# A change to a kernel

A Trainium2 kernel in raw Bass. Each change is traced through the code before it is run; then its result is given, and at the end why.

## The inputs

From the reference program:

~~~python
kernel_name = 'mk_adaln_d1_jaxref_r8_c30d81'
~~~

The reference program's inputs, by name, type and shape:

~~~text
L0_attn_hidden_states: float32 [16, 256, 256]
L0_attn_q_w: float32 [2048, 256]
L0_attn_q_b: float32 [2048]
L0_attn_k_w: float32 [2048, 256]
L0_attn_k_b: float32 [2048]
L0_attn_v_w: float32 [2048, 256]
L0_attn_v_b: float32 [2048]
L0_attn_a_w: float32 [16, 256]
L0_attn_a_b: float32 [16]
L0_attn_b_w: float32 [16, 256]
L0_attn_b_b: float32 [16]
L0_attn_og_w: float32 [2048, 256]
L0_attn_o_w: float32 [256, 2048]
L0_attn_o_b: float32 [256]
L0_ffn_gate_w: float32 [16, 256]
L0_ffn_w13: float32 [16, 352, 256]
L0_ffn_w2: float32 [16, 256, 176]
L0_ffn_sw13: float32 [704, 256]
L0_ffn_sw2: float32 [256, 352]
L0_c: float32 [16, 256]
L0_wmod: float32 [256, 1536]
~~~

## The kernel

This version passes the check below. Parts that the changes do not touch are left out, as marked.

~~~python
import concourse.bass as bass
from concourse import mybir
from contextlib import ExitStack
FP32 = mybir.dt.float32
F32R = mybir.dt.float32r
ALU = mybir.AluOpType
ACT = mybir.ActivationFunctionType
AX = mybir.AxisListType
P = 128
H = 256
KC = H // P
B = 16
L = 256
T = B * L
NT = T // P
ST = 512
TS = ST // P
NS = T // ST
BS = ST // L
NQ = 4
NH = 16
HG = 4
NG = NH // HG
CH = 64
E = 16
TOPK = 6
I = 176
IS = 2 * I
ER = P // E
ME = I // ER
MS = -(-IS // P)
NM = ME + MS
MW = 3 * H
LN_EPS = 1e-5
NORM_EPS2 = (1e-12 * float(P) ** 0.5) ** 2
SA, CA, GA, SB, CB, GB = range(6)
Q, K, V, G, O = range(5)
CHUNKS = ("turn", "beta", "zturn", "x1", "logits", "lturn", "wturn", "prep", "tile", "final")
NI = NQ * NG * 2
N = NI * TS
NU = NQ * NM * 2
def after(eng, sem, count):
    if count > 0:
        eng.wait_ge(sem, count)
def f32(ap):
    return ap.bitcast(FP32)
def heads(ap):
    return ap.rearrange("p (h d) -> p h d", d=P)
def supertile(i):
    return 2 * (i // (2 * NG)) + i % 2
def group(i):
    return (i % (2 * NG)) // 2
def plan():
    side = {(n, p): [] for n in range(N) for p in range(2)}
    late = {u: [] for u in range(NU)}
    def put(n, p, *task):
        side[n, p].append(task)
    def first_norm(s, *places):
        for at, task in zip(places, (("stats", "a", s), ("norm", "a", s), ("turn", "a", s, 0), ("turn", "a", s, 1),
                                     ("split", "a", s), ("beta", s), ("zturn", s), ("exp", s), ("one", s), ("log", s), ("soft", s),
                                     ("sum", s))):
            put(*at, *task)
    ROUTE = (("delta",), ("x1", 0), ("x1", 1), ("stats",), ("norm",), ("turn", 0), ("turn", 1), ("split",), ("logits",),
             ("lturn",), ("prob",), ("pick",), ("weigh",), ("wturn",))
    def route_task(s, kind, *part):
        return (kind, "f", s, *part) if kind in ("stats", "norm", "turn", "split") else (kind, s, *part)
# ... lines 67 to 101 left out
        for r, task in enumerate(ROUTE):
            late[2 + 28 * a + 2 * r].append(route_task(2 * (NQ - 1) + a, *task))
    for q in range(NQ):
        for a in range(2):
            for half in range(2):
                u = 2 * NM * (q + 1) + 1 + 2 * a + half
                if u < NU:
                    late[u].append(("final", q, a, half))
    return side, late
def build(nc, x, q_w, q_b, k_w, k_b, v_w, v_b, b_w, b_b, og_w, o_w, o_b, gate_w, w13, w2, sw13, sw2, c, wmod, out):
    ctx = ExitStack()
    with ctx:
        sb = lambda name, shape, dt=FP32: ctx.enter_context(nc.sbuf_tensor(name, shape, dt))
        bank = lambda name: ctx.enter_context(nc.psum_tensor(name, [P, 512], FP32))
        sem = lambda name: ctx.enter_context(nc.semaphore(name))
        dram = lambda name, shape: nc.dram_tensor(name, shape, FP32, kind="Internal").ap()
        ident_t = sb("ident", [P, P])
        ident = ident_t[:, :]
        mod = sb("mod", [P, 6 * KC, B])
        sign = sb("sign", [P, KC, B])
        ga_ob = sb("ga_ob", [P, KC, B])
        o_b_sb = sb("o_b_sb", [P, KC])
        b_b_sb = sb("b_b_sb", [P, NH])
        small_wt, silu_t = sb("small_wt", [P, KC, NH + E]), sb("silu_t", [P, KC, 2, B])
        small = sb("small", [P, 2, P])
        beta = sb("beta", [P, NT, NH])
        minus_half = sb("minus_half", [P, 2 * HG])
        primed = sb("primed", [P, 1])
        causal = sb("causal", [P, P])
        w_qkv = sb("w_qkv", [P, 2, 3, KC, 2, 512], F32R)
        w_gate, w_out = sb("w_gate", [P, KC, 2, 512], F32R), sb("w_out", [P, KC, 2, 512], F32R)
        h_t = sb("h_t", [P, 4, KC, 2, ST], F32R)
        bias = sb("bias", [P, 2, 3, HG * P])
        raw = [[sb(f"{n}_sb{b}", [P, HG * P]) for b in range(2)] for n in "qkv"]
        squares = sb("squares", [P, 2, HG * P])
        sumsq = [sb(f"sumsq{b}", [P, 2 * HG]) for b in range(2)]
        guarded = [sb(f"guarded{b}", [P, 2 * HG]) for b in range(2)]
        inv_norm = [sb(f"inv_norm{b}", [P, 2 * HG]) for b in range(2)]
        v_scale = [sb(f"v_scale{b}", [P, HG]) for b in range(2)]
        q_t, k_t = sb("q_t", [P, HG * P]), sb("k_t", [P, HG * P])
        scores = sb("scores", [P, HG * P])
        gate = sb("gate", [P, HG, ST])
        gated = [sb(f"gated{b}", [P, HG, P]) for b in range(2)]
        gated_hi, gated_lo = sb("gated_hi", [P, HG, ST], F32R), sb("gated_lo", [P, HG, ST], F32R)
        acc = sb("acc", [P, KC, 2 * ST])
        x_in, xn = sb("x_in", [P, TS, H]), sb("xn", [P, TS, H])
        stats, mean_var = sb("stats", [P, TS, 6]), sb("mean_var", [P, TS, 2])
        var_eps, rstd = sb("var_eps", [P, TS]), sb("rstd", [P, TS])
        h_f = sb("h_f", [P, KC, ST])
        z = sb("z", [P, TS * NH])
        soft = [sb(f"soft{j}", [P, TS * NH]) for j in range(3)]
        work = sb("work", [P, KC * ST])
        top, total = sb("top", [P, TS]), sb("total", [P, TS])
        prob_ext, rest = sb("prob_ext", [P, TS, E + 2]), sb("rest", [P, TS, E + 2])
        prob, picked = prob_ext[:, :, 0:E], sb("picked", [P, TS, E])
        largest = sb("largest", [P, TS, 8])
        nat = [sb(f"nat{b}", [P, 1024]) for b in range(2)]
        stage = [sb(f"stage{b}", [P, 2, 512], F32R) for b in range(2)]
        delta = work[:, :].rearrange("p (c n) -> p c n", c=KC)
        weights_t = h_f[0:E, 0, :]
        tiles_w = w_qkv[:, 0].rearrange("p k c s n -> p (k c s n)").rearrange("p (r s n) -> p r s n", r=4, s=2)
        x1_sb = w_qkv[:, 1].rearrange("p k c s n -> p (k c s n)")[:, 0:16 * H].rearrange("p (b t c) -> p b t c",
                                                                                       b=2, t=2 * TS)
        combine = [bias[:, b].rearrange("p k n -> p (k n)")[:, 0:2 * ST].rearrange("p (a n) -> p a n", a=2)
                   for b in range(2)]
        silu_g = [raw[Q][0], raw[K][0]]
        hid = [raw[V][0][:, :], squares[:, 0, :]]
        hid_hi, hid_lo = [w_gate[:, b, 0, :] for b in range(2)], [w_gate[:, b, 1, :] for b in range(2)]
        res = [r.rearrange("p (t c) -> p t c", c=H) for r in
               (q_t[:, :], k_t[:, :], gated[0][:, :, :].rearrange("p h n -> p (h n)"),
                gated[1][:, :, :].rearrange("p h n -> p (h n)"))]
        proj_ps = [bank("proj_ps0"), bank("proj_ps1")]
        qt_ps, kt_ps, s_ps, av_ps = bank("qt_ps"), bank("kt_ps"), bank("s_ps"), bank("av_ps")
        out_ps, misc = bank("out_ps"), bank("misc_ps")
        boot_ps = [qt_ps, kt_ps, s_ps, av_ps, qt_ps, kt_ps, s_ps, av_ps, av_ps, qt_ps]
        boot_before = [0, 0, 0, 0, 1, 2, 3, 4, 8, 0]
        late_wmod = [[work[:, 0:512], work[:, 512:1024]], [acc[:, 1, 0:512], acc[:, 1, 512:1024]]]
        y_ps = [[qt_ps, kt_ps], [s_ps, av_ps]]
        g_ps, u_ps = proj_ps[0], [proj_ps[1], out_ps]
        head_scr = dram("head_scr", (NG, 5, KC, P, 2 * 512))
        tile_scr = dram("tile_scr", (NM, P, 2, MW))
        h2_scr = dram("h2_scr", (NS, KC, P, 2 * ST))
        x1_scr = dram("x1_scr", (NS, P, TS, H))
        comb_scr = dram("comb_scr", (NS, E, ST))
        x_t = x.rearrange("b (a p) c -> (b a) p c", p=P)
        out_t = out.rearrange("b (a p) c -> (b a) p c", p=P)
        made = sem("constants_made")
        narrow_loaded, small_loaded = sem("narrow_loaded"), sem("small_loaded")
        wmod_loaded = [sem(f"wmod_loaded{j}") for j in range(2)]
        boot_loaded = [sem(f"boot_loaded{k}") for k in range(5)]
        c_ready, t_ready, t_copied = sem("m_silu"), sem("m_turned"), sem("m_copied")
        mod_ready, mod_copied, mod_turned, gained = sem("m_mod"), sem("m_mod_copied"), sem("m_mod_turned"), sem("m_gained")
        boot_turned, boot_hi, boot_lo, boot_stored = sem("boot_turned"), sem("boot_hi"), sem("boot_lo"), sem("boot_stored")
        w_loaded = [sem(f"w_loaded_{n}") for n in "qkvgo"]
        bias_loaded = [sem(f"bias_loaded{b}") for b in range(2)]
        projected = [sem(f"{n}_projected") for n in "qkv"]
        biased = [sem(f"{n}_biased") for n in "qkv"]
        gate_projected, gate_ready = sem("gate_projected"), sem("gate_ready")
        q_squared, k_squared, guard_done, inverted = (sem("q_squared"), sem("k_squared"),
                                                              sem("guard_done"), sem("inverted"))
        q_scaled, scale_done, v_scaled = sem("q_scaled"), sem("v_scale_done"), sem("v_scaled")
        q_turned, k_turned, qt_copied, kt_copied = sem("q_turned"), sem("k_turned"), sem("qt_copied"), sem("kt_copied")
        scored, masked, attended, gated_done = sem("scored"), sem("masked"), sem("attended"), sem("gated_done")
        gated_hi_done, gated_lo_done = sem("gated_hi_done"), sem("gated_lo_done")
        out_projected, added = sem("out_projected"), sem("added")
        x_loaded, stats_done, aggregated, eps_added, rstd_done = (sem("x_loaded"), sem("stats_done"), sem("aggregated"),
# ... lines 208 to 271 left out
        def _(sp):
            def load_x(kind, s):
                v = norm_at[kind, s]
                after(sp, xn_done, v)
                before = [t for t in norm_at if norm_at[t] == v - 1]
                if before and before[0][0] == "f":
                    sp.wait_ge(x1_stored, 16 * (before[0][1] + 1))
                sp.dma_start(x_in[:, :, :], x_t[s * TS:(s + 1) * TS].rearrange("t p c -> p t c")).then_inc(x_loaded, 16)
            def natural(kind, g):
                if kind == O:
                    return o_w[:, g * 512:(g + 1) * 512].rearrange("(c p) n -> p c n", p=P)
                return (q_w, k_w, v_w, og_w)[kind][g * 512:(g + 1) * 512, :].rearrange("(h p) n -> p h n", p=P)
            def load_nat(t):
# ... lines 285 to 287 left out
                else:
                    sp.wait_ge(nat_turned, u - 1)
                to, done = nat[u % 2], nat_loaded[u % 2]
                if t[0] == "prep":
                    _, g, kind = t
                    sp.dma_start(to[:, :].rearrange("p (h n) -> p h n", h=KC if kind == O else HG), natural(kind, g))\
                      .then_inc(done, 16)
                    return
                m = t[1]
                up = to[:, 0:2 * H].rearrange("p (j n) -> p j n", j=2)
                down = to[:, 2 * H:3 * H].rearrange("p (c n) -> p c n", c=KC)
                if m < ME:
                    for j in range(2):
# ... lines 301 to 333 left out
            def load_bias(gi):
                after(sp, biased[V], 8 * (gi - 1))
                for j, src in enumerate((q_b, k_b, v_b)):
                    sp.dma_start(bias[:, gi % 2, j, :],
                                 src[(gi % NG) * 512:(gi % NG + 1) * 512].rearrange("(a n) -> a n", a=1)
                                 .partition_broadcast(P).rearrange("p a n -> p (a n)")).then_inc(bias_loaded[gi % 2], 16)
            def store_stage(j, to):
                sp.wait_ge(stage_hi, j + 1)
                sp.wait_ge(stage_lo, j + 1)
                sp.dma_start(*to(f32(stage[j % 2][:, :, :]))).then_inc(stored[j % 2], 16)
            def stores(t):
                if t[0] == "prep":
# ... lines 346 to 369 left out
            def load_tile(w):
                m = w % NM
                after(sp, downed, 2 * (w - 4) + 2)
                sp.dma_start(f32(tiles_w[:, w % 4]), tile_scr[m]).then_inc(tile_loaded[w % 4], 16)
            def load_quarter(q):
                for a in range(2):
                    s = 2 * q + a
                    for h in range(KC):
                        j = stage_at["split", "f", s, h]
                        sp.wait_ge(stored[j % 2], stage_stored_by(j))
                    sp.wait_ge(comb_stored, 16 * (s + 1))
                    sp.dma_start(f32(h_t[:, s % 4]).rearrange("p c s n -> p c (s n)"),
                                 h2_scr[s].rearrange("c p n -> p c n")).then_inc(h2_loaded[q % 2], 16)
                    sp.dma_start(combine[q % 2][:, a, :], comb_scr[s].unsqueeze(1).broadcast_to([E, ER, ST]))\
                      .then_inc(comb_loaded[q % 2], 16)
            def load_x1(q):
                for a in range(2):
                    s = 2 * q + a
                    sp.wait_ge(x1_stored, 16 * (s + 1))
                    sp.dma_start(f32(x1_sb[:, q % 2, a * TS:(a + 1) * TS, :]), x1_scr[s]).then_inc(x1_loaded[q % 2], 16)
# ... lines 390 to 394 left out
            for h in range(KC):
                sp.dma_start(raw[Q][h][:, :], wmod_p[:, h, 0:512]).then_inc(wmod_loaded[0], 16)
            boot_nat = [nat[0][:, :], nat[1][:, :], gate[:, 0:2, :].rearrange("p a n -> p (a n)"),
                        gate[:, 2:4, :].rearrange("p a n -> p (a n)"), acc[:, 0, :]]
            for kind in range(5):
                sp.dma_start(boot_nat[kind].rearrange("p (h n) -> p h n", h=KC if kind == O else HG), natural(kind, 0))\
                  .then_inc(boot_loaded[kind], 16)
                if kind == V:
                    sp.dma_start(b_b_sb[:, :], b_b.rearrange("(a n) -> a n", a=1).partition_broadcast(P)
                                 .rearrange("p a n -> p (a n)")).then_inc(small_loaded, 16)
                    sp.dma_start(o_b_sb[:, :], o_b.rearrange("(c p) -> p c", p=P),
                                 allow_slow_non_contiguous=True).then_inc(small_loaded, 16)
                    load_bias(0)
            for j in range(2):
# ... lines 409 to 424 left out
            def prefetch(place):
                for t in coming.get(place, ()):
                    if t[0] == "x":
                        load_x(*t[1:])
                    else:
                        load_nat(t)
# ... lines 431 to 435 left out
            def boot_store(kind):
                src = w_qkv[:, 0, kind] if kind < 3 else (w_gate if kind == G else w_out)[:, :, :, :]
                sp.wait_ge(boot_hi, 2 * (kind + 1))
                sp.wait_ge(boot_lo, 2 * (kind + 1))
                sp.dma_start(head_scr[0, kind].rearrange("c p n -> p c n"), f32(src).rearrange("p c s n -> p c (s n)"))\
                  .then_inc(boot_stored, 16)
# ... lines 442 to 483 left out
                    sp.wait_ge(projected[V], N)
                    load_x1(0)
                if a == 0 and m == 10 and q + 1 < NQ:
                    after(sp, u_done, 2 * NM * q)
                    after(sp, hid_done, max(1, 2 * NM * q))
                    load_quarter(q + 1)
                    after(sp, summed_out, 4 * q)
                    load_x1(q + 1)
                if u == 0:
                    prefetch_late = [("f", 2 * (NQ - 1) + j) for j in range(2)]
                    load_x(*prefetch_late[0])
                for task in late[u]:
                    if task[0] == "norm" and task[2] == 2 * (NQ - 1):
                        load_x(*prefetch_late[1])
                    stores(task)
            for a in range(2):
                for half in range(2):
                    stores(("final", NQ - 1, a, half))
            for r in range(4):
                sp.wait_ge(res_stored[r], 16 * NQ)
        @block.gpsimd
        def _(pool):
            pool.memset(ident, 0.0)
            pool.memset(minus_half[:, :], -0.5)
            pool.memset(causal[:, :], 1.0)
            pool.memset(prob_ext[:, :, E:E + 2], 2.0).then_inc(made, 1)
            pool.wait_ge(made, 1)
            pool.affine_select(out=ident, in_=ident, compare_op=ALU.not_equal, fill=1.0, base=0,
                               pattern=[[-1, P]], channel_multiplier=1)
            pool.affine_select(out=causal[:, :], in_=causal[:, :], compare_op=ALU.is_ge, fill=0.0, base=0,
                               pattern=[[1, P]], channel_multiplier=-1).then_inc(made, 1)
            pool.wait_ge(made, 2)
            pool.memset(causal[0:CH, CH:P], 0.0).then_inc(made, 1)
            pool.wait_ge(made, 3)
            def do(task):
                if task[0] == "stats":
                    v = norm_at[task[1:3]]
                    pool.wait_ge(eps_added, v + 1)
                    after(pool, xn_done, v)
                    pool.tensor_tensor(rstd[:, :], var_eps[:, :], minus_half[:, 0:TS], ALU.pow).then_inc(rstd_done, 1)
                elif task[0] == "tile" and task[1] == NM - 2 and task[2] == 0:
                    u = nat_at["tile", NM - 1]
                    pool.wait_ge(nat_turned, u - 1)
                    pool.memset(nat[u % 2][:, :], 0.0).then_inc(nat_padded, 1)
            for task in boot:
                do(task)
            for n in range(N):
                i, t = divmod(n, TS)
                b, s, g = t % 2, supertile(i), group(i)
                for task in side[n, 0]:
                    do(task)
                pool.wait_ge(guard_done, n + 1)
                after(pool, q_scaled, n - 1)
                after(pool, scale_done, n - 1)
                pool.tensor_tensor(inv_norm[b][:, :], guarded[b][:, :], minus_half[:, :], ALU.pow).then_inc(inverted, 1)
                pool.wait_ge(inverted, n + 1)
                q = heads(raw[Q][b][:, :])
                pool.tensor_tensor(q, q, inv_norm[b][:, 0:HG].unsqueeze(2).broadcast_to([P, HG, P]), ALU.mult)\
                    .then_inc(q_scaled, 1)
                after(pool, v_scaled, n - 1)
                pool.wait_ge(beta_ready, s + 1)
                pool.tensor_tensor(v_scale[b][:, :], inv_norm[b][:, HG:2 * HG],
                                   beta[:, s * TS + t, g * HG:(g + 1) * HG], ALU.mult).then_inc(scale_done, 1)
                pool.wait_ge(scale_done, n + 1)
                pool.wait_ge(biased[V], n + 1)
                v = heads(raw[V][b][:, :])
                pool.tensor_tensor(v, v, v_scale[b][:, :].unsqueeze(2).broadcast_to([P, HG, P]), ALU.mult)\
                    .then_inc(v_scaled, 1)
                for task in side[n, 1]:
                    do(task)
            for u in range(NU):
                for task in late[u]:
                    do(task)
        @block.tensor
        def _(pe):
            pe.wait_ge(made, 3)
            ORDER = [(w, t) for t in range(2) for w in (Q, K, V)] + [("gate", h) for h in range(HG)] + \
                    [(w, t) for t in range(2, TS) for w in (Q, K, V)]
            def bank_free(i, what, t):
                at = ORDER.index((what, t)) - 2
                before, u = ORDER[at]
                j = i if at >= 0 else i - 1
                if before == "gate":
                    after(pe, gate_ready, HG * j + u + 1)
                else:
                    after(pe, biased[before], TS * j + u + 1)
                return proj_ps[ORDER.index((what, t)) % 2]
            def split_product(out, products):
                n = 3 * len(products)
                for j, ((w_hi, w_lo), (x_hi, x_lo)) in enumerate(products):
                    for m, (w, y) in enumerate(((w_hi, x_hi), (w_lo, x_hi), (w_hi, x_lo))):
                        mm = pe.matmul(out, w, y, start=(j == 0 and m == 0), stop=(3 * j + m == n - 1))
                return mm
            def chunk(task):
                if task in last_final[1:]:
                    pe.wait_ge(hid_done, NU)
                    return side_bank[task][0]
                after(pe, side_bank[task][1], bank_at[task])
                if task in added_by:
                    after(pe, added, 2 * added_by[task])
                return side_bank[task][0]
            def do(task):
                kind = task[0]
                if kind == "turn":
# ... lines 588 to 657 left out
            narrow = squares[0:B, :, :].rearrange("p a n -> p (a n)")
            silu_c = q_t[0:B, 0:H]
            pe.wait_ge(c_ready, 1)
            pe.wait_ge(narrow_loaded, 48)
# ... lines 662 to 668 left out
            def mod_product(j, ps, pieces):
                pe.wait_ge(wmod_loaded[j], 32 * (1 + j))
                for i, piece in enumerate(pieces):
                    for h in range(KC):
                        for r in range(4):
                            mm = pe.matmul(ps[r * 2 * B:(r + 1) * 2 * B, i * P:(i + 1) * P],
                                           silu_t[:, h, :, :].rearrange("p a b -> p (a b)"),
                                           piece[h][:, r * P:(r + 1) * P], start=(h == 0), stop=(h == KC - 1))
                mm.then_inc(mod_ready, 1)
            def mod_turn(j, ps, n):
                pe.wait_ge(mod_copied, j + 1)
                for i in range(n):
                    mm = pe.transpose(ps[:, i * P:(i + 1) * P], small[:, i, :], ident)
                mm.then_inc(mod_turned, 1)
            boot_nat = [nat[0][:, :], nat[1][:, :], gate[:, 0:2, :].rearrange("p a n -> p (a n)"),
                        gate[:, 2:4, :].rearrange("p a n -> p (a n)"), acc[:, 0, :]]
            def boot_chunk(kind, h):
                j = 2 * kind + h
                after(pe, boot_lo, boot_before[j])
                if j == 9:
                    pe.wait_ge(qt_copied, 1)
                pe.wait_ge(boot_loaded[kind], 16)
                for r in range(HG):
                    at = h * 512 + r * P if kind == O else r * H + h * P
                    mm = pe.transpose(boot_ps[j][:, r * P:(r + 1) * P], boot_nat[kind][:, at:at + P], ident)
                mm.then_inc(boot_turned, 1)
            mod_product(0, proj_ps[1], [raw[Q]])
            mod_turn(0, proj_ps[0], 1)
            for h in range(KC):
# ... lines 698 to 721 left out
            def project_gate(i, h):
                gi, s = i // 2, supertile(i)
                if h == 0 and i % 2 == 0:
                    if gi == 0:
                        pe.wait_ge(boot_lo, 8)
                    else:
                        pe.wait_ge(w_loaded[G], 16 * gi)
                ps = bank_free(i, "gate", h)
                split_product(ps[:, :], [([w_gate[:, k, r, h * P:(h + 1) * P] for r in range(2)],
                                          [h_t[:, s % 4, k, r, :] for r in range(2)]) for k in range(KC)])\
                    .then_inc(gate_projected, 1)
# ... lines 733 to 739 left out
                    else:
                        pe.wait_ge(w_loaded[O], 16 * gi)
                after(pe, added, 2 * i + k)
                if k == 0:
                    after(pe, side_freed[1], second_by[min(TS * (i + 1) + 2, N)])
                split_product(out_ps[:, :], [([w_out[:, k, r, h * P:(h + 1) * P] for r in range(2)],
                                              [gated_hi[:, h, :], gated_lo[:, h, :]]) for h in range(HG)])\
                    .then_inc(out_projected, 1)
            def turn(n):
                b = (n - 1) % 2
                pe.wait_ge(q_scaled, n)
                after(pe, qt_copied, n - 1)
                if n == 2:
                    pe.wait_ge(boot_lo, 10)
                if n == 1:
                    pe.wait_ge(boot_lo, 6)
                for h in range(HG):
                    mm = pe.transpose(qt_ps[:, h * P:(h + 1) * P], raw[Q][b][:, h * P:(h + 1) * P], ident)
                mm.then_inc(q_turned, 1)
                pe.wait_ge(biased[K], n)
                after(pe, kt_copied, n - 1)
                for h in range(HG):
                    mm = pe.transpose(kt_ps[:, h * P:(h + 1) * P], raw[K][b][:, h * P:(h + 1) * P], ident)
                mm.then_inc(k_turned, 1)
            def score(n):
                pe.wait_ge(qt_copied, n)
                pe.wait_ge(kt_copied, n)
                after(pe, masked, n - 1)
                if n == 1:
                    pe.wait_ge(gained, 3)
                for h in range(HG):
                    for c in range(P // CH):
                        at = slice(h * P + c * CH, h * P + (c + 1) * CH)
                        mm = pe.matmul(s_ps[c * CH:(c + 1) * CH, at], k_t[:, at], q_t[:, at], start=True, stop=True)
                mm.then_inc(scored, 1)
            def attend(n):
                pe.wait_ge(masked, n)
                pe.wait_ge(v_scaled, n)
                after(pe, gated_done, n - 1)
                if n == 1:
                    pe.wait_ge(boot_lo, 10)
                for h in range(HG):
                    at = slice(h * P, (h + 1) * P)
                    mm = pe.matmul(av_ps[:, at], raw[V][(n - 1) % 2][:, at], scores[:, at], start=True, stop=True)
                mm.then_inc(attended, 1)
            def up(u, j):
                w, a = divmod(u, 2)
                q, m = divmod(w, NM)
                s = 2 * q + a
                ps, done = (g_ps, g_done) if j == 0 else (up_bank(u), u_done)
                if j == 0:
                    if a == 0:
                        pe.wait_ge(tile_loaded[w % 4], 16 * (w // 4 + 1))
                    if m == 0 and a == 0:
                        pe.wait_ge(h2_loaded[q % 2], 32 * (q // 2 + 1))
                    after(pe, silu_done, u)
                    if u == 0:
                        pe.wait_ge(biased[V], N)
                        pe.wait_ge(gate_ready, HG * NI)
                else:
                    after(pe, hid_done, u - 1)
                    if u == 1:
                        pe.wait_ge(side_freed[0], misc_used)
                    if u == 3:
                        pe.wait_ge(added, 2 * NI)
                wt = tiles_w[:, w % 4]
                split_product(ps[:, :], [([wt[:, r, j * H + h * P:j * H + (h + 1) * P] for r in range(2)],
                                          [h_t[:, s % 4, h, r, :] for r in range(2)]) for h in range(KC)])\
                    .then_inc(done, 1)
            def down(u):
                w, a = divmod(u, 2)
                q, m = divmod(w, NM)
                if m == 0:
# ... lines 813 to 817 left out
                    else:
                        pe.wait_ge(masked, N)
                        pe.wait_ge(gated_done, N)
                pe.wait_ge(hid_hi_done, u + 1)
                for h in range(KC):
                    at = slice(2 * H + h * P, 2 * H + (h + 1) * P)
                    for j, (r, y) in enumerate(((0, hid_hi[a]), (1, hid_hi[a]), (0, hid_lo[a]))):
                        if h == 0 and j == 2:
# ... lines 826 to 829 left out
            for n in range(N + 2):
# ... lines 831 to 856 left out
                if n == 1:
                    pe.wait_ge(boot_lo, 7)
                    mod_product(1, s_ps[:, 0:2 * P], late_wmod)
                if n < 2:
                    boot_chunk((G, O)[n], 1)
                if n == 1:
                    mod_turn(1, s_ps[:, 2 * P:4 * P], 2)
                if n < N:
                    for task in side[n, 1]:
# ... lines 866 to 886 left out
        def _(act):
            def prime_silu():
                act.activation(primed[:, :], minus_half[:, 0:1], ACT.Silu)
# ... lines 890 to 970 left out
            act.wait_ge(narrow_loaded, 48)
            act.activation(q_t[0:B, 0:H], narrow[:, 0:H], ACT.Silu).then_inc(c_ready, 1)
            def boot_part(kind, h):
                j = 2 * kind + h
                to = w_qkv[:, 0, kind, h, 0, :] if kind < 3 else (w_gate if kind == G else w_out)[:, h, 0, :]
                act.wait_ge(boot_turned, j + 1)
                act.activation(to, boot_ps[j][:, :], ACT.Copy).then_inc(boot_hi, 1)
            def copy_mod(j, ps, n):
                act.wait_ge(mod_ready, j + 1)
                if j:
                    act.wait_ge(side_filled, chunk_at["zturn", 0] + 1)
                act.activation(small[:, 0:n, :].rearrange("p a n -> p (a n)"), ps[:, 0:n * P], ACT.Copy)\
                   .then_inc(mod_copied, 1)
# ... lines 984 to 996 left out
            def copy_turned(n):
                act.wait_ge(q_turned, n)
                after(act, scored, n - 1)
                act.activation(q_t[:, :], qt_ps[:, :], ACT.Copy).then_inc(qt_copied, 1)
                act.wait_ge(k_turned, n)
                act.activation(k_t[:, :], kt_ps[:, :], ACT.Copy).then_inc(kt_copied, 1)
            def square(n, what):
                act.wait_ge(biased[what], n + 1)
                after(act, guard_done, n - 1)
                for h in range(HG):
                    at = slice(h * P, (h + 1) * P)
                    m = act.activation(squares[:, what, at], raw[what][n % 2][:, at], ACT.Square,
                                       accum_out=sumsq[n % 2][:, what * HG + h:what * HG + h + 1])
                m.then_inc((q_squared, k_squared)[what], 1)
            def hi_part(n):
                i, t = divmod(n - 1, TS)
                act.wait_ge(gated_done, n)
                after(act, out_projected, 2 * i)
                act.activation(gated_hi[:, :, t * P:(t + 1) * P], gated[t % 2][:, :, :], ACT.Copy)\
                   .then_inc(gated_hi_done, 1)
            def silu_gate(i, h):
                act.wait_ge(gate_projected, HG * i + h + 1)
                after(act, gated_done, TS * i)
                act.activation(gate[:, h, :], proj_ps[h % 2][:, :], ACT.Silu).then_inc(gate_ready, 1)
            def scale_y(q, a):
                act.wait_ge(downed, 2 * (q * NM + NM - 1) + a + 1)
                after(act, side_filled, chunk_at["final", q - 1, a, 1] + 1 if q else 0)
                for j in range(BS):
                    at = (2 * q + a) * BS + j
                    m = act.activation(acc[:, 0, a * ST + j * L:a * ST + (j + 1) * L], y_ps[a][0][:, j * L:(j + 1) * L],
                                       ACT.Copy, scale=mod[:, GB * KC, at:at + 1])
                m.then_inc(y_scaled[0], 1)
            def silu(u):
                act.wait_ge(g_done, u + 1)
                after(act, hid_done, u - 1)
                act.activation(silu_g[u % 2][:, :], g_ps[:, :], ACT.Silu).then_inc(silu_done, 1)
            def hi_hidden(u):
                act.wait_ge(hid_done, u + 1)
                after(act, downed, u - 1)
                act.activation(hid_hi[u % 2], hid[u % 2], ACT.Copy).then_inc(hid_hi_done, 1)
            for n in range(N + 2):
# ... lines 1038 to 1051 left out
                if n == 1:
                    copy_mod(1, s_ps, 2)
                if n == 1:
                    for h in range(KC):
# ... lines 1056 to 1079 left out
        def _(dve):
            def do(task):
# ... lines 1082 to 1099 left out
                elif kind == "norm":
# ... lines 1101 to 1106 left out
                    for t in range(TS):
                        m = dve.tensor_scalar(xn[:, t, :], x_in[:, t, :], mean_var[:, t, 0:1], rstd[:, t:t + 1],
                                              ALU.subtract, ALU.mult)
                    m.then_inc(xn_done, 1)
                elif kind == "split":
# ... lines 1112 to 1124 left out
                elif kind == "zturn":
# ... lines 1126 to 1130 left out
                    dve.tensor_tensor(z[:, :].rearrange("p (t h) -> p t h", h=NH),
                                      misc[:, 0:P].rearrange("p (t h) -> p t h", t=TS)[:, :, 0:NH],
                                      b_b_sb[:, :].unsqueeze(1).broadcast_to([P, TS, NH]), ALU.add).then_inc(z_done, 1)
                    dve.wait_ge(z_done, s + 1)
                    dve.nop().then_inc(freed, 1)
                    after(dve, soft_step, 4 * s)
                    dve.scalar_tensor_tensor(out=soft[0][:, :], in0=z[:, :], scalar=-1.0, in1=z[:, :], op0=ALU.mult,
                                             op1=ALU.min).then_inc(soft_abs, 1)
                elif kind == "one":
# ... lines 1140 to 1149 left out
                elif kind == "sum":
                    s = task[1]
                    dve.wait_ge(soft_step, 4 * s + 2)
                    dve.tensor_tensor(soft[1][:, :], soft[1][:, :], soft[0][:, :], ALU.mult).then_inc(soft_step, 1)
                    dve.wait_ge(soft_step, 4 * s + 3)
                    dve.tensor_tensor(soft[2][:, :], soft[2][:, :], soft[1][:, :], ALU.subtract).then_inc(soft_step, 1)
# ... lines 1156 to 1159 left out
                elif kind == "x1":
                    s, half = task[1:]
                    dve.wait_ge(side_filled, chunk_at[task] + 1)
                    dve.wait_ge(x_loaded, 16 * (norm_at["f", s] + 1))
                    at = slice(2 * half, 2 * half + 2)
                    dve.tensor_tensor(x_in[:, at, :], misc[:, :].rearrange("p (t c) -> p t c", t=2), x_in[:, at, :],
                                      ALU.add).then_inc(x1_done, 1)
                    dve.wait_ge(x1_done, 2 * s + half + 1)
                    dve.nop().then_inc(freed, 1)
                elif kind == "lturn":
# ... lines 1170 to 1173 left out
                    dve.wait_ge(topped, s + 1)
                    dve.tensor_tensor(prob, logits, top[:, :].unsqueeze(2).broadcast_to([P, TS, E]),
                                      ALU.subtract).then_inc(shifted, 1)
                    dve.wait_ge(shifted, s + 1)
                    dve.nop().then_inc(freed, 1)
                elif kind in ("pick", "weigh"):
                    s = task[1]
                    step = 9 * s
                    by_expert = total[:, :].unsqueeze(2).broadcast_to([P, TS, E])
                    if kind == "pick":
                        dve.wait_ge(exp_done, s + 1)
# ... lines 1185 to 1187 left out
                        dve.wait_ge(route_step, step + 2)
                        dve.tensor_tensor(prob, prob, by_expert, ALU.mult).then_inc(route_step, 1)
                        dve.wait_ge(route_step, step + 3)
                        for t in range(TS):
# ... lines 1192 to 1200 left out
                        dve.scalar_tensor_tensor(out=picked[:, :, :], in0=rest[:, :, 0:E], scalar=0.0, in1=prob,
                                                 op0=ALU.is_lt, op1=ALU.mult).then_inc(route_step, 1)
                    else:
                        dve.wait_ge(route_step, step + 6)
# ... lines 1205 to 1209 left out
                        dve.wait_ge(route_step, step + 9)
                        dve.tensor_tensor(picked[:, :, :], picked[:, :, :], by_expert, ALU.mult).then_inc(weighed, 1)
                elif kind == "prep" or kind == "tile":
                    j = stage_at[task]
# ... lines 1214 to 1246 left out
            dve.tensor_scalar(gain, gain, 1.0, None, ALU.add).then_inc(gained, 1)
            def boot_part(kind, h):
                j = 2 * kind + h
                to = w_qkv[:, 0, kind, h] if kind < 3 else (w_gate if kind == G else w_out)[:, h]
                dve.wait_ge(boot_hi, j + 1)
                dve.tensor_tensor(to[:, 1, :], boot_ps[j][:, :], f32(to[:, 0, :]), ALU.subtract).then_inc(boot_lo, 1)
            turned = ("turn", "a", 0, 1)
            dve.wait_ge(side_filled, chunk_at[turned] + 1)
            dve.wait_ge(gained, 2)
            for j in range(BS):
                m = dve.tensor_scalar(h_f[:, 1, j * L:(j + 1) * L], side_bank[turned][0][:, j * L:(j + 1) * L],
                                      mod[:, CA * KC + 1, j:j + 1], mod[:, SA * KC + 1, j:j + 1], ALU.mult, ALU.add)
            m.then_inc(half_modulated, 1)
            boot_part(Q, 0)
            boot_part(Q, 1)
            dve.wait_ge(half_modulated, 1)
            dve.wait_ge(modulated, 1)
            dve.nop().then_inc(modulated, 1)
            dve.nop().then_inc(side_bank[turned][1], 1)
            do(("split", "a", 0))
            boot_part(K, 0)
            boot_part(K, 1)
            boot_part(V, 0)
            boot_part(V, 1)
            def late_modulation():
                dve.wait_ge(mod_turned, 2)
                dve.tensor_copy(mod[:, 4:12, :], s_ps[:, 2 * P:4 * P].rearrange("p (r d b) -> p r d b", r=8, d=2)[:, :, 0, :])\
                   .then_inc(gained, 1)
                dve.wait_ge(made, 3)
                dve.wait_ge(gained, 3)
                gain = mod[:, CB * KC:(CB + 1) * KC, :]
                dve.tensor_scalar(gain, gain, 1.0, None, ALU.add).then_inc(gained, 1)
                steps = 4
                for w in (GA, GB):
                    m, s = mod[:, w * KC:(w + 1) * KC, :], sign[:, :, :]
                    dve.wait_ge(gained, steps)
                    dve.tensor_scalar(s, m, 0.0, 2.0, ALU.is_ge, ALU.mult).then_inc(gained, 1)
                    dve.wait_ge(gained, steps + 1)
                    dve.scalar_tensor_tensor(out=m, in0=m, scalar=-1.0, in1=m, op0=ALU.mult, op1=ALU.max).then_inc(gained, 1)
                    dve.wait_ge(gained, steps + 2)
                    dve.tensor_scalar(m, m, 0.25, None, ALU.max).then_inc(gained, 1)
                    dve.wait_ge(gained, steps + 3)
                    dve.scalar_tensor_tensor(out=m, in0=s, scalar=-1.0, in1=m, op0=ALU.add, op1=ALU.mult).then_inc(gained, 1)
                    steps += 4
                dve.wait_ge(gained, steps)
                for h in range(KC):
                    dve.tensor_scalar(ga_ob[:, h, :], mod[:, GA * KC + h, :], o_b_sb[:, h:h + 1], None, ALU.mult)\
                       .then_inc(gained, 1)
            def add_bias(n, what):
                i, t = divmod(n, TS)
                if what == Q and n % 8 == 0:
                    dve.wait_ge(bias_loaded[(n // 8) % 2], 48 * (n // 16 + 1))
                dve.wait_ge(projected[what], n + 1)
                after(dve, (q_turned, k_turned, attended)[what], n - 1)
                at = (t + what) % 2
                dve.tensor_tensor(raw[what][t % 2][:, :], proj_ps[at][:, :], bias[:, (i // 2) % 2, what, :], ALU.add)\
                   .then_inc(biased[what], 1)
            def mask(n):
                dve.wait_ge(scored, n)
                after(dve, attended, n - 1)
                dve.tensor_tensor(heads(scores[:, :]), heads(s_ps[:, :]),
                                  causal[:, :].unsqueeze(1).broadcast_to([P, HG, P]), ALU.mult).then_inc(masked, 1)
            def sum_squares(n):
                dve.wait_ge(q_squared, n + 1)
                dve.wait_ge(k_squared, n + 1)
                after(dve, inverted, n - 1)
                dve.tensor_scalar(guarded[n % 2][:, :], sumsq[n % 2][:, :], NORM_EPS2, None, ALU.max).then_inc(guard_done, 1)
            def apply_gate(n):
                i, t = divmod(n - 1, TS)
                dve.wait_ge(attended, n)
                dve.wait_ge(gate_ready, HG * (i + 1))
                after(dve, gated_hi_done, n - 2)
                after(dve, gated_lo_done, n - 2)
                dve.tensor_tensor(gated[t % 2][:, :, :], heads(av_ps[:, :]), gate[:, :, t * P:(t + 1) * P], ALU.mult)\
                   .then_inc(gated_done, 1)
            def lo_part(n):
                i, t = divmod(n - 1, TS)
                at = slice(t * P, (t + 1) * P)
                dve.wait_ge(gated_hi_done, n)
                after(dve, out_projected, 2 * i)
                dve.tensor_tensor(gated_lo[:, :, at], gated[t % 2][:, :, :], f32(gated_hi[:, :, at]), ALU.subtract)\
                   .then_inc(gated_lo_done, 1)
            def add_out(i, h):
                g, a = group(i), i % 2
                dve.wait_ge(out_projected, 2 * i + h + 1)
                sums = acc[:, h, a * ST:(a + 1) * ST]
                if g == 0:
                    after(dve, delta_done, supertile(i) - 1)
                    dve.tensor_copy(sums, out_ps[:, :]).then_inc(added, 1)
                else:
                    dve.wait_ge(added, 2 * (i - 2) + h + 1)
                    dve.tensor_tensor(sums, out_ps[:, :], sums, ALU.add).then_inc(added, 1)
            def scale_y(q, a):
                dve.wait_ge(downed, 2 * (q * NM + NM - 1) + a + 1)
                after(dve, side_filled, chunk_at["final", q - 1, a, 1] + 1 if q else 0)
                for j in range(BS):
                    at = (2 * q + a) * BS + j
                    m = dve.tensor_scalar(acc[:, 1, a * ST + j * L:a * ST + (j + 1) * L],
                                          y_ps[a][1][:, j * L:(j + 1) * L], mod[:, GB * KC + 1, at:at + 1], None, ALU.mult)
                m.then_inc(y_scaled[1], 1)
            def weigh(u):
                w, a = divmod(u, 2)
                q, m = divmod(w, NM)
                dve.wait_ge(silu_done, u + 1)
                if m < ME:
                    if m == 0 and a == 0:
                        dve.wait_ge(comb_loaded[q % 2], 32 * (q // 2 + 1))
                    dve.tensor_tensor(silu_g[a][:, :], silu_g[a][:, :], combine[q % 2][:, a, :], ALU.mult)\
                       .then_inc(weighted, 1)
            def multiply(u):
                w, a = divmod(u, 2)
                q, m = divmod(w, NM)
                if m < ME:
                    dve.wait_ge(weighted, 2 * (q * ME + m) + a + 1)
                dve.wait_ge(u_done, u + 1)
                after(dve, hid_hi_done, u - 1)
                after(dve, hid_lo_done, u - 1)
                dve.tensor_tensor(hid[a], up_bank(u)[:, :], silu_g[a][:, :], ALU.mult).then_inc(hid_done, 1)
            def lo_hidden(u):
                a = u % 2
                dve.wait_ge(hid_hi_done, u + 1)
                after(dve, downed, u - 1)
                dve.tensor_tensor(hid_lo[a], hid[a], f32(hid_hi[a]), ALU.subtract).then_inc(hid_lo_done, 1)
# ... lines 1370 to 1424 left out
_INS = ['L0_attn_hidden_states', 'L0_attn_q_w', 'L0_attn_q_b', 'L0_attn_k_w', 'L0_attn_k_b', 'L0_attn_v_w',
        'L0_attn_v_b', 'L0_attn_b_w', 'L0_attn_b_b', 'L0_attn_og_w', 'L0_attn_o_w', 'L0_attn_o_b',
        'L0_ffn_gate_w', 'L0_ffn_w13', 'L0_ffn_w2', 'L0_ffn_sw13', 'L0_ffn_sw2', 'L0_c', 'L0_wmod']
def kernel(**inputs):
# ... lines 1429 to 1434 left out
    for name in _INS:
        a = _np.ascontiguousarray(inputs[name])
        arrays[f"in_{name}_dram"] = a
        args.append(nc.dram_tensor(f"in_{name}_dram", a.shape, _mybir.dt.from_np(a.dtype), kind="ExternalInput").ap())
    out = nc.dram_tensor("out_dram", (B, L, H), _mybir.dt.float32, kind="ExternalOutput").ap()
# ... lines 1440 to 1443 left out
~~~

## The check

Each version is built for the chip and then run in the instruction-level simulator with its race detector on. The run must end, and the outputs must be finite and agree with the reference within bounds. A version can fail by a data race, a semaphore race, a deadlock, NaN or inf, wrong values, a read of memory that it has not written, or a refusal by the build. The simulator fills memory that was never written with NaN and refuses most reads of bytes that still belong to an earlier tile.

## Change 1, to the kernel above

~~~diff
--- before.py
+++ after.py
@@ -127,7 +127,7 @@
         beta = sb("beta", [P, NT, NH])
         minus_half = sb("minus_half", [P, 2 * HG])
         primed = sb("primed", [P, 1])
-        causal = sb("causal", [P, P])
+        causal = sb("causal", [P, CH])
         w_qkv = sb("w_qkv", [P, 2, 3, KC, 2, 512], F32R)
         w_gate, w_out = sb("w_gate", [P, KC, 2, 512], F32R), sb("w_out", [P, KC, 2, 512], F32R)
         h_t = sb("h_t", [P, 4, KC, 2, ST], F32R)
@@ -139,7 +139,7 @@
         inv_norm = [sb(f"inv_norm{b}", [P, 2 * HG]) for b in range(2)]
         v_scale = [sb(f"v_scale{b}", [P, HG]) for b in range(2)]
         q_t, k_t = sb("q_t", [P, HG * P]), sb("k_t", [P, HG * P])
-        scores = sb("scores", [P, HG * P])
+        scores = sb("scores", [P, HG * CH])
         gate = sb("gate", [P, HG, ST])
         gated = [sb(f"gated{b}", [P, HG, P]) for b in range(2)]
         gated_hi, gated_lo = sb("gated_hi", [P, HG, ST], F32R), sb("gated_lo", [P, HG, ST], F32R)
@@ -176,6 +176,7 @@
         boot_ps = [qt_ps, kt_ps, s_ps, av_ps, qt_ps, kt_ps, s_ps, av_ps, av_ps, qt_ps]
         boot_before = [0, 0, 0, 0, 1, 2, 3, 4, 8, 0]
         late_wmod = [[work[:, 0:512], work[:, 512:1024]], [acc[:, 1, 0:512], acc[:, 1, 512:1024]]]
+        attended_ps = [av_ps[:, 0:HG * CH], s_ps[:, HG * CH:2 * HG * CH]]
         y_ps = [[qt_ps, kt_ps], [s_ps, av_ps]]
         g_ps, u_ps = proj_ps[0], [proj_ps[1], out_ps]
         head_scr = dram("head_scr", (NG, 5, KC, P, 2 * 512))
@@ -509,12 +510,14 @@
             pool.memset(prob_ext[:, :, E:E + 2], 2.0).then_inc(made, 1)
             pool.wait_ge(made, 1)
             pool.affine_select(out=ident, in_=ident, compare_op=ALU.not_equal, fill=1.0, base=0,
-                               pattern=[[-1, P]], channel_multiplier=1)
-            pool.affine_select(out=causal[:, :], in_=causal[:, :], compare_op=ALU.is_ge, fill=0.0, base=0,
-                               pattern=[[1, P]], channel_multiplier=-1).then_inc(made, 1)
+                               pattern=[[-1, P]], channel_multiplier=1).then_inc(made, 1)
             pool.wait_ge(made, 2)
-            pool.memset(causal[0:CH, CH:P], 0.0).then_inc(made, 1)
+            pool.affine_select(out=causal[0:CH, :], in_=causal[0:CH, :], compare_op=ALU.is_ge, fill=0.0, base=0,
+                               pattern=[[1, CH]], channel_multiplier=-1).then_inc(made, 1)
             pool.wait_ge(made, 3)
+            pool.affine_select(out=causal[CH:P, :], in_=causal[CH:P, :], compare_op=ALU.is_ge, fill=0.0, base=0,
+                               pattern=[[1, CH]], channel_multiplier=-1).then_inc(made, 1)
+            pool.wait_ge(made, 4)
             def do(task):
                 if task[0] == "stats":
                     v = norm_at[task[1:3]]
@@ -556,7 +559,7 @@
                     do(task)
         @block.tensor
         def _(pe):
-            pe.wait_ge(made, 3)
+            pe.wait_ge(made, 4)
             ORDER = [(w, t) for t in range(2) for w in (Q, K, V)] + [("gate", h) for h in range(HG)] + \
                     [(w, t) for t in range(2, TS) for w in (Q, K, V)]
             def bank_free(i, what, t):
@@ -765,12 +768,13 @@
                 pe.wait_ge(qt_copied, n)
                 pe.wait_ge(kt_copied, n)
                 after(pe, masked, n - 1)
+                after(pe, gated_done, n - 1)
                 if n == 1:
                     pe.wait_ge(gained, 3)
                 for h in range(HG):
                     for c in range(P // CH):
                         at = slice(h * P + c * CH, h * P + (c + 1) * CH)
-                        mm = pe.matmul(s_ps[c * CH:(c + 1) * CH, at], k_t[:, at], q_t[:, at], start=True, stop=True)
+                        mm = pe.matmul(s_ps[c * CH:(c + 1) * CH, h * CH:(h + 1) * CH], k_t[:, at], q_t[:, at], start=True, stop=True)
                 mm.then_inc(scored, 1)
             def attend(n):
                 pe.wait_ge(masked, n)
@@ -779,8 +783,11 @@
                 if n == 1:
                     pe.wait_ge(boot_lo, 10)
                 for h in range(HG):
-                    at = slice(h * P, (h + 1) * P)
-                    mm = pe.matmul(av_ps[:, at], raw[V][(n - 1) % 2][:, at], scores[:, at], start=True, stop=True)
+                    at, to = slice(h * P, (h + 1) * P), slice(h * CH, (h + 1) * CH)
+                    for c in range(P // CH):
+                        rows = slice(c * CH, (c + 1) * CH)
+                        mm = pe.matmul(attended_ps[c][:, to], raw[V][(n - 1) % 2][rows, at], scores[rows, to],
+                                       start=True, stop=True)
                 mm.then_inc(attended, 1)
             def up(u, j):
                 w, a = divmod(u, 2)
@@ -1272,7 +1279,7 @@
                 dve.wait_ge(mod_turned, 2)
                 dve.tensor_copy(mod[:, 4:12, :], s_ps[:, 2 * P:4 * P].rearrange("p (r d b) -> p r d b", r=8, d=2)[:, :, 0, :])\
                    .then_inc(gained, 1)
-                dve.wait_ge(made, 3)
+                dve.wait_ge(made, 4)
                 dve.wait_ge(gained, 3)
                 gain = mod[:, CB * KC:(CB + 1) * KC, :]
                 dve.tensor_scalar(gain, gain, 1.0, None, ALU.add).then_inc(gained, 1)
@@ -1304,8 +1311,9 @@
             def mask(n):
                 dve.wait_ge(scored, n)
                 after(dve, attended, n - 1)
-                dve.tensor_tensor(heads(scores[:, :]), heads(s_ps[:, :]),
-                                  causal[:, :].unsqueeze(1).broadcast_to([P, HG, P]), ALU.mult).then_inc(masked, 1)
+                dve.tensor_tensor(scores[:, :].rearrange("p (h n) -> p h n", n=CH),
+                                  s_ps[:, 0:HG * CH].rearrange("p (h n) -> p h n", n=CH),
+                                  causal[:, :].unsqueeze(1).broadcast_to([P, HG, CH]), ALU.mult).then_inc(masked, 1)
             def sum_squares(n):
                 dve.wait_ge(q_squared, n + 1)
                 dve.wait_ge(k_squared, n + 1)
@@ -1317,8 +1325,11 @@
                 dve.wait_ge(gate_ready, HG * (i + 1))
                 after(dve, gated_hi_done, n - 2)
                 after(dve, gated_lo_done, n - 2)
-                dve.tensor_tensor(gated[t % 2][:, :, :], heads(av_ps[:, :]), gate[:, :, t * P:(t + 1) * P], ALU.mult)\
-                   .then_inc(gated_done, 1)
+                for c in range(P // CH):
+                    m = dve.tensor_tensor(gated[t % 2][:, :, c * CH:(c + 1) * CH],
+                                          attended_ps[c].rearrange("p (h n) -> p h n", n=CH),
+                                          gate[:, :, t * P + c * CH:t * P + (c + 1) * CH], ALU.mult)
+                m.then_inc(gated_done, 1)
             def lo_part(n):
                 i, t = divmod(n - 1, TS)
                 at = slice(t * P, (t + 1) * P)
~~~

### Trace

1. Hunks in order.
 - `causal` goes from [128,128] to [128,64].
 - `scores` goes from [128,512] to [128,256].
 - New `attended_ps`: columns 0:256 of `av_ps` and columns 256:512 of `s_ps`.
 - Pool setup: `ident` select raises `made` to 2, selects on `causal[0:64]` and `causal[64:128]` raise it to 3 and 4. The corner memset goes.
 - The tensor engine's first wait is `made` 4.
 - `score`: new wait on `gated_done` n-1; output columns become h*64.
 - `attend`: two matmuls of 64 rows per head, into the two entries of `attended_ps`.
 - `late_modulation` waits for `made` 4.
 - `mask`: reads `s_ps[:, 0:256]`, writes `scores` with 64 columns per head.
 - `apply_gate`: two vector instructions, one per chunk; the second increments `gated_done`.

2. Space. Both SBUF tensors shrink, by 256 and 1024 bytes per partition. No bank is added. `HG * CH` = 256, so `s_ps[:, 256:512]` ends at the bank's last column.

3. Mask constants. The four memsets precede `made` 1, and Pool waits for 1. The `ident` select gives 2, the upper causal select 3, the lower 4, with a wait after each. Is a reader left on an old count? The printed consumers are PE (`ident`) and DVE (`causal`), both moved to 4. `late_modulation` supplies the DVE wait; its `gained` 3 also precedes `score(1)`, which waits for it. Other `made` waits may lie in omitted lines, but a wait for 1 still covers the memsets, such as `minus_half`.

4. Mask values. In the old kernel a key p and query x inside one head kept x-p >= 0, with the corner at rows 0:64, columns 64:128 zeroed. Rows 64:128, columns 0:64 were zero by the select. Only the two diagonal triangles survived. The upper new select keeps x-p >= 0 for p in 0..63. Does the lower one count channels from partition 64 or from the operand's start? With a start-relative channel, base 0 gives the same triangle; with absolute numbering it would be all zero. The Trainium skill does not say for this instruction. An operand is a start address and a channel count, which fits start-relative counting but does not prove it. This remains a small risk of wrong values.

5. Scores written before being read. For h=0, c=0 writes rows 0:64, columns 0:64 and c=1 writes rows 64:128, columns 0:64. For h=3 the columns are 192:256. All 128 rows of columns 0:256 are filled, exactly the region `mask` reads. The contraction uses all 128 partitions of `k_t` and `q_t`, and the two outputs start at 0 and 64, which are valid column tiles. Each matmul is a single start/stop group, so the clearing of bits in the bank costs no partial sum.

6. Attend arithmetic. For h=1, c=1: stationary `raw[V][64:128, 128:256]`, moving `scores[64:128, 64:128]`, output [128,64] at `s_ps[:, 320:384]`. Both operands start at partition 64. The old product summed over 128 keys, but off-diagonal blocks were zero, so 64 keys give the same sum. `apply_gate` places it at `gated[:, 1, 64:128]` with gate columns t*128+64 to t*128+128. That matches the old column order.

7. Row tiles in one bank. The PSUM page of the Trainium skill warns that two TensorE writes from different row tiles to one bank and quadrant may collide. Here c=0 always writes `av_ps` and c=1 always `s_ps`, so the two row tiles of one call never share a bank. Does a neighbour on PE write `s_ps` in another tiling? `score(n)` writes it with full rows, and `attend(n)` follows `pe.wait_ge(masked, n)`, which needs `scored` n. In the other direction `score(n+1)` waits for `gated_done` n, which needs `attended` n. Both directions are closed by completion.

8. Vector access to `s_ps` against PE. `mask(n)` reads columns 0:256 while `attend(n)` would write 256:512 of the same bank: a collision if unordered. `pe.wait_ge(masked, n)` closes it. `apply_gate(n)` reads 256:512 while `score(n+1)` would write 0:256: `after(pe, gated_done, n - 1)` in `score` closes it, with value n for `score(n+1)`. For n=1 it is a no-op, and the earlier users of `s_ps` (boot, modulation) end before `gained` 3.

9. Last trip. `s_ps` is next `y_ps[1][0]`. In `down` the printed branch waits `masked` N and `gated_done` N, so the last read of columns 256:512 is finished. `av_ps` has the same guard.

10. The `gated_done` increment now sits on the second of two vector instructions. Could the first still be reading `av_ps`? VectorE is strict FIFO by the skill, and its per-instruction pipeline flush keeps the next instruction from starting before the pipe empties unless unheld. Both have one PSUM and one SBUF tensor input starting at partition 0, and write `gated` from partition 0. The second is longer-lived than the first and of equal length, and by the strict FIFO its completion follows. The two write disjoint columns, so nothing depends between them. Each has one PSUM input, which is legal.

11. Can the new wait close a cycle? `score(n)` needs `apply_gate(n-1)`, hence `attend(n-1)` earlier on PE and `apply_gate(n-1)` ahead of `mask(n)` on DVE. The calls are in lines left out. Printed evidence: `turn(1)`, then the modulation at n == 1, must precede `score(1)`; `project_out` counts side work up to TS*(i+1)+2, so the loop's N+2 trips fit `attend(n)` in trip n+1, before the output projection of its item. A trip order with `attend(n-1)` after `score(n)` would hang, but nothing printed shows it.

12. Gate dependency of that wait. `score(2)` needs `gated_done` 1, which needs `gate_ready` 4. `ORDER` places all four gate products after tile 1 and before tile 2; projections of tile 2 belong to a later trip. For n=5 (i=1, t=0 next), `gated_done` 4 needs only gates of item 0. `silu_gate(1)` waits for `gated_done` 4, which does not depend on `score(6)`. No cycle appears in the printed lines.

13. Buffer reuse. `mask(n)` overwrites `scores` after `attended` n-1, and that increment sits on the last of the eight matmuls, which complete in program order. `raw[V]` is still released by the same increment.

14. Weighing. No printed line gives a certain fault. A deadlock by hidden call order ranks first among the possibilities, then the lower triangle's channel count. The riskiest new access is the `apply_gate` read of `s_ps[:, 256:512]`, closed by `score`'s `gated_done` wait and by `down`'s wait for N. The forecast is a pass.

Verdict before the run: it passes the check (chance of passing: 71 in 100).

### Result

The version passed the check. It also gave the right result on a Trainium2 chip.

## Why change 1 passed

A near version failed with a data race:

~~~text
PsumBankConflict: PSUM bank conflict (core 0): PE WRITE(av_ps) and the earlier PE WRITE(av_ps) both use PSUM bank 5, partitions 0-31, and nothing orders them: the earlier instruction is PE instruction #193 and engine PE is only synchronized with PE instructions through #186. PSUM collision: two Tensor Engine matmuls from different row tiles (stationary operands at SBUF partitions 0 and 64, tiling mode 64x128) write the same PSUM bank quadrant (partitions 0-127 and 0-127) without ordering. The PE array runs different row tiles of one tiling mode concurrently; on trn2 this is NRT error 1004 (PSUM_COLLISION) at 4 or more fp32 columns per matmul and silently wrong sums at 1-2 columns.
[cut]
~~~

From that version to this one (the hunks that bear on the fault; 5 others are left out):

~~~diff
--- before.py
+++ after.py
@@ -177,4 +177,5 @@
         boot_before = [0, 0, 0, 0, 1, 2, 3, 4, 8, 0]
         late_wmod = [[work[:, 0:512], work[:, 512:1024]], [acc[:, 1, 0:512], acc[:, 1, 512:1024]]]
+        attended_ps = [av_ps[:, 0:HG * CH], s_ps[:, HG * CH:2 * HG * CH]]
         y_ps = [[qt_ps, kt_ps], [s_ps, av_ps]]
         g_ps, u_ps = proj_ps[0], [proj_ps[1], out_ps]
@@ -766,4 +769,5 @@
                 pe.wait_ge(kt_copied, n)
                 after(pe, masked, n - 1)
+                after(pe, gated_done, n - 1)
                 if n == 1:
                     pe.wait_ge(gained, 3)
@@ -771,5 +775,5 @@
                     for c in range(P // CH):
                         at = slice(h * P + c * CH, h * P + (c + 1) * CH)
-                        mm = pe.matmul(s_ps[c * CH:(c + 1) * CH, at], k_t[:, at], q_t[:, at], start=True, stop=True)
+                        mm = pe.matmul(s_ps[c * CH:(c + 1) * CH, h * CH:(h + 1) * CH], k_t[:, at], q_t[:, at], start=True, stop=True)
                 mm.then_inc(scored, 1)
             def attend(n):
@@ -780,8 +784,9 @@
                     pe.wait_ge(boot_lo, 10)
                 for h in range(HG):
-                    at = slice(h * P, (h + 1) * P)
+                    at, to = slice(h * P, (h + 1) * P), slice(h * CH, (h + 1) * CH)
                     for c in range(P // CH):
-                        rows, to = slice(c * CH, (c + 1) * CH), slice(h * P + c * CH, h * P + (c + 1) * CH)
-                        mm = pe.matmul(av_ps[:, to], raw[V][(n - 1) % 2][rows, at], scores[rows, to], start=True, stop=True)
+                        rows = slice(c * CH, (c + 1) * CH)
+                        mm = pe.matmul(attended_ps[c][:, to], raw[V][(n - 1) % 2][rows, at], scores[rows, to],
+                                       start=True, stop=True)
                 mm.then_inc(attended, 1)
             def up(u, j):
@@ -1307,6 +1312,7 @@
                 dve.wait_ge(scored, n)
                 after(dve, attended, n - 1)
-                dve.tensor_tensor(heads(scores[:, :]), heads(s_ps[:, :]),
-                                  causal[:, :].unsqueeze(1).broadcast_to([P, HG, P]), ALU.mult).then_inc(masked, 1)
+                dve.tensor_tensor(scores[:, :].rearrange("p (h n) -> p h n", n=CH),
+                                  s_ps[:, 0:HG * CH].rearrange("p (h n) -> p h n", n=CH),
+                                  causal[:, :].unsqueeze(1).broadcast_to([P, HG, CH]), ALU.mult).then_inc(masked, 1)
             def sum_squares(n):
                 dve.wait_ge(q_squared, n + 1)
@@ -1320,6 +1326,9 @@
                 after(dve, gated_hi_done, n - 2)
                 after(dve, gated_lo_done, n - 2)
-                dve.tensor_tensor(gated[t % 2][:, :, :], heads(av_ps[:, :]), gate[:, :, t * P:(t + 1) * P], ALU.mult)\
-                   .then_inc(gated_done, 1)
+                for c in range(P // CH):
+                    m = dve.tensor_tensor(gated[t % 2][:, :, c * CH:(c + 1) * CH],
+                                          attended_ps[c].rearrange("p (h n) -> p h n", n=CH),
+                                          gate[:, :, t * P + c * CH:t * P + (c + 1) * CH], ALU.mult)
+                m.then_inc(gated_done, 1)
             def lo_part(n):
                 i, t = divmod(n - 1, TS)
~~~

The easiest place to break was `attend`, where each head's product became two matmuls whose stationary operands start at partitions 0 and 64, with no wait between them.

The deciding rule is in the message and the PSUM page of the Trainium skill: different row tiles of one tiling mode must not write one PSUM bank quadrant unordered. The near version sent both chunks to `av_ps[:, to]`. Its message reports exactly that: two PE writes to `av_ps`, row tiles 0 and 64, in 64x128 mode. It gives no head or chunk indices, so the pair is likely neighbouring c=0 and c=1 matmuls. They write different columns, but share the bank.

Here `attended_ps[c]` sends c=0 to `av_ps[:, 0:256]` and c=1 to `s_ps[:, 256:512]`. The compact scores, written to `h * CH:(h + 1) * CH`, free that upper half.

Sharing `s_ps` creates new orders. `pe.wait_ge(masked, n)` puts `score(n)` and the mask's read before `attend(n)`. `after(pe, gated_done, n - 1)` in `score` puts `apply_gate(n-1)`, and so `attend(n-1)`, before `score(n)`. The near version lacks that second wait, and did not need it, since its results stayed out of `s_ps`. This version without the wait: not run.

The trace in hindsight. Step 7 decided it: row tile 0 always writes `av_ps`, row tile 64 always `s_ps`. Step 8 closed the bank that sharing adds. No step that decides the outcome is false.

Step 10's completion order of the two vector instructions is partly a guess. Each handles 4 × 64 = 256 elements per partition, so the second is not "longer-lived", and since both start at partition 0 the flush need not hold it back; the order rests on the strict FIFO. Steps 11 and 12 rest on left-out call order ("projections of tile 2 belong to a later trip"). Step 9's branch in `down` is only partly printed.

The pass settles step 11's possible deadlock for this build, and the correct values in simulator and on chip settle step 4's doubt: the lower select's channel counts from the operand's start, giving the same triangle.

To carry over. If a bank is borrowed for this, check the waits against its other writers and readers in both directions.
